# Rework of the load-completion semaphores for the transposed adjacency and the self-edge rows

A Trainium2 kernel in raw Bass, reviewed for correctness before it was run.

## The reference

~~~python
import numpy as np
import jax
import jax.numpy as jnp
def _softmax(x, axis=-1):
    return jax.nn.softmax(x, axis=axis)
def _gelu(x):
    return jax.nn.gelu(x, approximate=True)
def _silu(x):
    return jax.nn.silu(x)
def _sigmoid(x):
    return jax.nn.sigmoid(x)
def _layernorm(x, axis=-1, eps=1e-05):
    m = jnp.mean(x, axis=axis, keepdims=True)
    v = jnp.var(x, axis=axis, keepdims=True)
    return (x - m) / jnp.sqrt(v + eps)
def _scatter_add(tgt, idx, src, axis=0):
    return tgt.at[idx].add(src)
def _segment_sum(src, seg, n):
    return jax.ops.segment_sum(src, seg, n)
kernel_name = 'mk_adj_resnorm_d2_adj_r2_1e5351'
def setup_inputs(seed: int=0):
    np.random.seed(seed)
    _w = jnp.asarray
    def _rec_inputs():
        import jax
        import jax.numpy as jnp
        _gk = jax.random.key(seed)
        x = -0.003407 + 1.001 * jax.random.normal(jax.random.fold_in(_gk, 1), (512, 128), jnp.float32)
        _a = jax.random.bernoulli(jax.random.fold_in(_gk, 2), 0.03125, (512, 512))
        _a = jnp.logical_or(_a, jnp.swapaxes(_a, -1, -2))
        _a = jnp.logical_or(_a, jnp.eye(512, dtype=bool))
        adj = _a.astype(jnp.int32)
        return (x, adj)
    x, adj = _rec_inputs()
    def _L0_gnn_setup():
        import jax, jax.numpy as jnp
        import numpy as np
        N = 512
        H = 128
        key = jax.random.key(seed)
        k1, k2, k3, k4, k5, k6, k7 = jax.random.split(key, 7)
        s = 1.0 / np.sqrt(H)
        node_features = jax.random.normal(k1, (N, H), dtype=jnp.float32)
        adjacency_matrix = jax.random.randint(k2, (N, N), 0, 2, dtype=jnp.int32)
        edge_table = jax.random.normal(k3, (N * N, H), dtype=jnp.float32)
        w_ih = jax.random.uniform(k4, (3 * H, H), minval=-s, maxval=s, dtype=jnp.float32)
        w_hh = jax.random.uniform(k5, (3 * H, H), minval=-s, maxval=s, dtype=jnp.float32)
        b_ih = jax.random.uniform(k6, (3 * H,), minval=-s, maxval=s, dtype=jnp.float32)
        b_hh = jax.random.uniform(k7, (3 * H,), minval=-s, maxval=s, dtype=jnp.float32)
        return {'node_features': node_features, 'adjacency_matrix': adjacency_matrix, 'edge_table': edge_table, 'w_ih': w_ih, 'w_hh': w_hh, 'b_ih': b_ih, 'b_hh': b_hh}
    _L0_gnn_all = _L0_gnn_setup()
    _L0_gnn_in = {k: v for k, v in _L0_gnn_all.items() if k in ('edge_table', 'w_ih', 'w_hh', 'b_ih', 'b_hh')}
    del _L0_gnn_all
    def _L1_gnn_setup():
        import jax, jax.numpy as jnp
        import numpy as np
        N = 6144
        IN_DIM = 128
        OUT_DIM = 128
        LR_SLOPE = 0.01
        NEG_INF = -9e+16
        key = jax.random.key(seed)
        k1, k2, k3, k4 = jax.random.split(key, 4)
        emb_mat = jax.random.normal(k1, (N, IN_DIM), dtype=jnp.float32)
        adj_mat = jax.random.randint(k2, (N, N), 0, 2, dtype=jnp.int32)
        W = jax.random.normal(k3, (OUT_DIM, IN_DIM), dtype=jnp.float32) * (2.0 / (IN_DIM + OUT_DIM)) ** 0.5
        a = jax.random.normal(k4, (2 * OUT_DIM, 1), dtype=jnp.float32) * (2.0 / (2 * OUT_DIM + 1)) ** 0.5
        return {'emb_mat': emb_mat, 'adj_mat': adj_mat, 'W': W, 'a': a}
    _L1_gnn_all = _L1_gnn_setup()
    _L1_gnn_in = {k: v for k, v in _L1_gnn_all.items() if k in ('W', 'a')}
    del _L1_gnn_all
    return {'x': x, 'adj': adj, 'L0_gnn_edge_table': _L0_gnn_in['edge_table'], 'L0_gnn_w_ih': _L0_gnn_in['w_ih'], 'L0_gnn_w_hh': _L0_gnn_in['w_hh'], 'L0_gnn_b_ih': _L0_gnn_in['b_ih'], 'L0_gnn_b_hh': _L0_gnn_in['b_hh'], 'L1_gnn_W': _L1_gnn_in['W'], 'L1_gnn_a': _L1_gnn_in['a']}
def reference(x, adj, L0_gnn_edge_table, L0_gnn_w_ih, L0_gnn_w_hh, L0_gnn_b_ih, L0_gnn_b_hh, L1_gnn_W, L1_gnn_a):
    import jax
    import jax.numpy as jnp
    def _L0_gnn_ref(node_features, adjacency_matrix, edge_table, w_ih, w_hh, b_ih, b_hh):
        import jax, jax.numpy as jnp
        import numpy as np
        N = 512
        H = 128
        n, h = node_features.shape
        T = edge_table.reshape(n, n, h)
        adj = adjacency_matrix.astype(node_features.dtype)
        agg = jnp.einsum('ij,jh,ijh->ih', adj, node_features, T)
        gi = agg @ w_ih.T + b_ih
        gh = node_features @ w_hh.T + b_hh
        ir, iz, in_ = jnp.split(gi, 3, axis=-1)
        hr, hz, hn = jnp.split(gh, 3, axis=-1)
        r = jax.nn.sigmoid(ir + hr)
        z = jax.nn.sigmoid(iz + hz)
        nn_ = jnp.tanh(in_ + r * hn)
        return (1.0 - z) * nn_ + z * node_features
    def _L1_gnn_ref(emb_mat, adj_mat, W, a):
        import jax, jax.numpy as jnp
        import numpy as np
        N = 6144
        IN_DIM = 128
        OUT_DIM = 128
        LR_SLOPE = 0.01
        NEG_INF = -9e+16
        out_dim = W.shape[0]
        e_new = emb_mat @ W.T
        a1 = a[:out_dim, :]
        a2 = a[out_dim:, :]
        source_scores = e_new @ a1
        target_scores = e_new @ a2
        e = source_scores + target_scores.T
        e = jax.nn.leaky_relu(e, negative_slope=LR_SLOPE)
        e = jnp.where(adj_mat > 0, e, NEG_INF)
        attention = jax.nn.softmax(e, axis=-1)
        e_transf = attention @ e_new
        return jax.nn.relu(e_transf)
    x = _layernorm(x + _L0_gnn_ref(x, adj, L0_gnn_edge_table, L0_gnn_w_ih, L0_gnn_w_hh, L0_gnn_b_ih, L0_gnn_b_hh), axis=-1)
    x = _layernorm(x + _L1_gnn_ref(x, adj, L1_gnn_W, L1_gnn_a), axis=-1)
    return x
_drawn_inputs = setup_inputs
def setup_inputs(seed=0):
    import zlib
    import numpy as np
    out = dict(_drawn_inputs(seed))
    spreads = {}
    factors = {'L0_gnn_b_ih': 4.982, 'L0_gnn_b_hh': 6.916}
    for name, (base, spread) in spreads.items():
        noise = np.random.default_rng([zlib.crc32(name.encode()), seed]).standard_normal(out[name].shape)
        drawn = base * np.exp(spread * noise) if base else spread * noise
        out[name] = jnp.asarray(drawn.astype(out[name].dtype))
    for name, factor in factors.items():
        out[name] = (out[name] * factor).astype(out[name].dtype)
    return out
~~~

## The kernel before

This version failed with a semaphore race:

~~~text
SemaphoreRace: DVE (I-647) waits for semaphore $100 adj_in0 >= 16, which can be met by SP (I-52) (incremented it to 16) and also by SP (I-53) (incremented it to 32): on hardware the wait may pass after either.
~~~

Parts that the change does not touch are left out, as marked.

~~~python
from contextlib import ExitStack
import concourse.bass as bass
from concourse import mybir
F32 = mybir.dt.float32
BF16 = mybir.dt.bfloat16
F16 = mybir.dt.float16
I32 = mybir.dt.int32
U32 = mybir.dt.uint32
ALU = mybir.AluOpType
ACT = mybir.ActivationFunctionType
P = 128
TOP = 8
SPLIT = 2
CAP_A = 8
FACTS = 2
HALVES = 2
DENSE = 128
BLOCK = 2
QUAD = 4
STRIP = 32
BATCH = 4
SINGLES = 3
SORTED_TILES = ((0, 32, 6), (32, 32, 4), (64, 64, 7), (128, 128, 10), (256, 128, 7), (384, 128, 4))
ROW_BUFFERS = 8
HOT_BUFFERS = 4
DENSE_BUFFERS = 10
EPS = 1e-5
MASKED = -9e16
LEAST = -3e38
QUAD_PACE = 13, 10
ORDER_STEP = 1
PERM_STEP = 3
SORT_STEPS = (3, 5, 8, 10, 12, 14)
B_ROUND_STEPS = (4, 5, 6, 7, 8, 9, 10, 11, 12, 13, 15)
SORT_X_STEPS = (6, 7)
FACTS_STEP = 8
OWN_STEP = 5
CENTRE_STEP = 4
BOUND_STEPS = (10, 11, 13, 15)
RING_BYTES = 2048
OPEN_STEPS = (18, 26)
WARM = (19, 4)
def resgnn_kernel(nc, x, xT, adj, adjT, own, own_T, T, w_ihT, w_hhT, b_ihT, b_hhT, W, WT, aT, out):
    N, H = x.shape
    TILES = N // P
    SPARSE = N - DENSE
    PART = SPARSE // SPLIT
    PARTS = TILES * SPLIT
    BLOCKS = DENSE // BLOCK
    QUADS = DENSE // QUAD
    GROUPS = QUADS // QUAD
    QUAD_BLOCKS = QUAD // BLOCK
    PART_BATCHES = CAP_A // BATCH
    assert H == P and GROUPS * QUAD * QUAD == DENSE and T.shape[0] == N * N
    S_TILES = len(SORTED_TILES)
    COPIES = [P // ranks for _, ranks, _ in SORTED_TILES]
    SLOTS = [slots for _, _, slots in SORTED_TILES]
    TAKEN = [COPIES[u] * SLOTS[u] for u in range(S_TILES)]
    ROUNDS = [-(-TAKEN[u] // TOP) for u in range(S_TILES)]
# ... lines 60 to 62 left out
    B_BATCHES = [(u, SLOT_0[u] + k, min(BATCH, SLOTS[u] - k)) for u in range(S_TILES - 1)
# ... lines 64 to 67 left out
    A_ALL = PARTS * PART_BATCHES
    ALL = A_ALL + len(B_BATCHES)
    QUAD_STEPS = [min(g for g in range(ALL) if g * QUAD_PACE[0] // QUAD_PACE[1] > m) for m in range(QUADS)]
    def size(g):
        return BATCH if g < A_ALL else B_BATCHES[g - A_ALL][2]
    def arrived(g):
        return sum(16 * size(b) for b in range(g % ROW_BUFFERS, g + 1, ROW_BUFFERS))
    with ExitStack() as ctx:
        def sb(name, shape, dt=F32):
            return ctx.enter_context(nc.sbuf_tensor(name, shape, dt))
        def sem(name):
            return ctx.enter_context(nc.semaphore(name))
        def bank(name):
            return ctx.enter_context(nc.psum_tensor(name, [P, 512], F32))
# ... lines 82 to 87 left out
        own_at = sb("own_at", [P, TILES])
        own_idx = sb("own_idx", [P, 1], I32)
        own_key = sb("own_key", [P, TILES, SPARSE])
        adj_own = sb("adj_own", [P, TILES], I32)
        own_f = sb("own_f", [P, TILES])
        own_row = sb("own_row", [P, TILES, H])
        row_off = sb("row_off", [P, TILES])
        neg_half = sb("neg_half", [P, TILES])
        x_facts = sb("x_facts", [P, TILES, H + FACTS])
        adj_j = sb("adj_j", [P, TILES, N], I32)
        adj_i = sb("adj_i", [P, TILES, N], I32)
        x_t = sb("x_t", [P, N])
# ... lines 100 to 109 left out
        dense_out = sb("dense_out", [P, 2, H])
        key = sb("key", [P, PARTS, PART])
        key_h = sb("key_h", [P, TILES, SPARSE], F16)
        perm_h = sb("perm_h", [P, TILES, S_TILES * P], F16)
# ... lines 114 to 150 left out
        one_z = sb("one_z", [P, N])
        n_part = sb("n_part", [P, N])
        stats = sb("stats", [P, TILES, 6])
        moments = sb("moments", [P, TILES, 2])
        var_eps = sb("var_eps", [P, TILES])
        rstd = sb("rstd", [P, TILES])
        shift2 = sb("shift2", [P, TILES])
        stats2 = sb("stats2", [P, TILES, 6])
        moments2 = sb("moments2", [P, TILES, 2])
        var_eps2 = sb("var_eps2", [P, TILES])
        rstd2 = sb("rstd2", [P, TILES])
        x1 = sb("x1", [P, TILES, H])
        bound = sb("bound", [P, TILES, N])
        e_ext = sb("e_ext", [P, TILES, H + 2])
        target_diag = sb("target_diag", [P, TILES, P])
        score, leaky, masked = adj_f, scratch, perm[:, :, 0:N]
        top_score = sb("top_score", [P, TILES])
        neg_top = sb("neg_top", [P, TILES])
        prob = t_dense[:, 0:2, :, :].rearrange("p a b n -> p (a b) n")
        prob_sum = sb("prob_sum", [P, TILES])
        prob_t = t_dense[:, 2:4, :, :].rearrange("p a b (c i) -> p (a b) c i", i=P)
        x1_scaled = sb("x1_scaled", [P, TILES, H])
        eps_scaled = sb("eps_scaled", [P, TILES])
        y2 = t_dense[:, 4, 0, :].rearrange("p (t h) -> p t h", h=H)
        out_sb = t_dense[:, 4, 1, :].rearrange("p (t h) -> p t h", h=H)
        ps_agg, ps_key, ps_x, ps_sx, ps_a, ps_b, ps_r, ps_z = (
            bank(f"ps_{n}") for n in ("agg", "key", "x", "sx", "a", "b", "r", "z"))
        SORTED_BANKS = (ps_sx, ps_b)
        DENSE_BANKS = (ps_r, ps_z)
        R_BANKS = (ps_r, ps_a)
        Z_BANKS = (ps_z, ps_x)
        N_BANKS = (ps_sx, ps_b)
        Y_PLACES = ((ps_agg, 0), (ps_agg, 1), (ps_r, 0), (ps_r, 1))
        E_BANKS = (ps_key, ps_z)
        ps_t = ps_sx
        PROB_BANKS = (ps_b, ps_a, ps_x, ps_z)
        OUT_BANKS = (ps_agg, ps_r, ps_key, ps_sx)
        adj_in = [sem(f"adj_in{c}") for c in range(TILES)]
        x_in, adj_i_in, gru_in, att_in = (sem(n) for n in ("x_in", "adj_i_in", "gru_in", "att_in"))
        key_made, consts_ready, ident_zero, taken_ready = (
            sem(n) for n in ("key_made", "consts_ready", "ident_zero", "taken_ready"))
        own_key_ready, own_idx_ready, slots_ready, own_in, own_f_ready, own_made = (
            sem(n) for n in ("own_key_ready", "own_idx_ready", "slots_ready", "own_in", "own_f_ready", "own_made"))
        key_in_psum, x_in_psum = sem("key_in_psum"), sem("x_in_psum")
        key_ready, top_ready, idx_ready = (sem(n) for n in ("key_ready", "top_ready", "idx_ready"))
        gathered = [sem(f"gathered{b}") for b in range(ROW_BUFFERS)]
        hot_apart, hot_made, made, added = (sem(n) for n in ("hot_apart", "hot_made", "made", "added"))
        dense_in = [sem(f"dense_in{b}") for b in range(DENSE_BUFFERS)]
        adj_d_zero, adj_d_ready, dense_made, dense_done, dense_copied, dense_folded = (
            sem(n) for n in ("adj_d_zero", "adj_d_ready", "dense_made", "dense_done", "dense_copied", "dense_folded"))
        counted, odd_ready, leaves_ready, order_ready, neg_order_ready = (
            sem(n) for n in ("counted", "odd_ready", "leaves_ready", "order_ready", "neg_order_ready"))
        diag_ready, order_spread, ranked, rank_key_ready, perm_ready = (
            sem(n) for n in ("diag_ready", "order_spread", "ranked", "rank_key_ready", "perm_ready"))
        facts_ready, x_sorted, key_h_ready, perm_h_ready, key_sorted = (
            sem(n) for n in ("facts_ready", "x_sorted", "key_h_ready", "perm_h_ready", "key_sorted"))
        s_facts_ready, spare_ready, most_ready, left_ready = (
            sem(n) for n in ("s_facts_ready", "spare_ready", "most_ready", "left_ready"))
        replaced, s_top_ready, s_sel_ready, s_row_ready = (
            sem(n) for n in ("replaced", "s_top_ready", "s_sel_ready", "s_row_ready"))
        c_adj_ready, c_turn, c_in, c_made, c_left = (
            sem(n) for n in ("c_adj_ready", "c_turn", "c_in", "c_made", "c_left"))
        bias_sum, bias_ready, hn_done, hn_ready, agg_done, agg_copied, gates_done = (
            sem(n) for n in ("bias_sum", "bias_ready", "hn_done", "hn_ready", "agg_done", "agg_copied", "gates_done"))
        tanh_r, tanh_z, r_hn, n_sum, n_ready, x_part_ready, one_z_ready, n_part_ready = (
            sem(n) for n in ("tanh_r", "tanh_z", "r_hn", "n_sum", "n_ready", "x_part_ready", "one_z_ready",
                             "n_part_ready"))
        y_turned, stats_ready, moments_ready, var_ready, rstd_ready, shift2_ready = (
            sem(n) for n in ("y_turned", "stats_ready", "moments_ready", "var_ready", "rstd_ready", "shift2_ready"))
        x1_ready = sem("x1_ready")
        att_done, att_ready, centre_ready, centred, w_ext_ready, bound_ready = (
            sem(n) for n in ("att_done", "att_ready", "centre_ready", "centred", "w_ext_ready", "bound_ready"))
        e_done, e_ready, target_diag_ready, target_done, score_ready, leaky_ready, top_score_ready, neg_top_ready = (
            sem(n) for n in ("e_done", "e_ready", "target_diag_ready", "target_done", "score_ready", "leaky_ready",
                             "top_score_ready", "neg_top_ready"))
        prob_ready, prob_turned, prob_t_ready, prob_t_by_dve, mixed, scaled = (
            sem(n) for n in ("prob_ready", "prob_turned", "prob_t_ready", "prob_t_by_dve", "mixed", "scaled"))
        y2_ready, stats2_ready, moments2_ready, var2_ready, rstd2_ready, out_ready, last_out_ready, stored = (
            sem(n) for n in ("y2_ready", "stats2_ready", "moments2_ready", "var2_ready", "rstd2_ready",
                             "out_ready", "last_out_ready", "stored"))
        CONSTS = 4
        def sorted_x(t, n=H, to=0):
            return SORTED_BANKS[t // 3][:, (t % 3) * (H + FACTS) + to:(t % 3) * (H + FACTS) + to + n]
        def half_of(h):
            return slice(h * (N // 2), (h + 1) * (N // 2))
        def extended(t, first, n):
            at = t % 2 * (H + 2) + first
            return E_BANKS[t // 2][:, at:at + n]
        def y_rows(t):
            bank, place = Y_PLACES[t]
            return bank[:, place * P:(place + 1) * P]
        block = ctx.enter_context(nc.Block())
        @block.sync
        def _(sp):
            adjT_v = adjT.rearrange("(p c) i -> p c i", c=TILES)
            T_v = T.rearrange("(i p c) h -> p i (c h)", p=P, c=TILES)
            def load_dense(k):
                if k >= DENSE_BUFFERS:
                    sp.wait_ge(dense_done, k - DENSE_BUFFERS + 1)
                i = SPARSE + k * BLOCK
                sp.dma_start(t_dense[:, k % DENSE_BUFFERS, :, :], T_v[:, i:i + BLOCK, :]).then_inc(
                    dense_in[k % DENSE_BUFFERS], 16)
            sp.dma_start(adj_j[:, 0, 0:PART], adjT_v[:, 0, 0:PART]).then_inc(adj_in[0], 16)
            sp.dma_start(adj_j[:, 0, PART:N], adjT_v[:, 0, PART:N]).then_inc(adj_in[0], 16)
            sp.dma_start(x_facts[:, :, 0:H], x.rearrange("(p c) h -> p c h", c=TILES)).then_inc(x_in, 16)
            for c in range(1, TILES):
                sp.dma_start(adj_j[:, c, :], adjT_v[:, c, :]).then_inc(adj_in[c], 16)
            for k in range(2 * QUAD_BLOCKS):
                load_dense(k)
            for to, of in ((x_t, xT), (w_ih, w_ihT), (w_hh, w_hhT), (b_ih, b_ihT), (b_hh, b_hhT)):
                sp.dma_start(to[:, :], of).then_inc(gru_in, 16)
            for k in range(2 * QUAD_BLOCKS, 4 * QUAD_BLOCKS):
                load_dense(k)
            for to, of in ((w_att[:, :], W), (w_ext[:, 0:H], WT), (a_att[:, :], aT)):
                sp.dma_start(to, of).then_inc(att_in, 16)
            sp.dma_start(adj_own[:, :], own).then_inc(own_in, 16)
            sp.dma_start(own_row[:, 1:TILES, :], own_T.rearrange("(p c) h -> p c h", c=TILES)[:, 1:TILES, :]).then_inc(own_in, 16)
            for k in range(4 * QUAD_BLOCKS, 8 * QUAD_BLOCKS):
                load_dense(k)
            sp.dma_start(adj_i[:, :, :], adj.rearrange("(c p) j -> p c j", p=P)).then_inc(adj_i_in, 16)
            for k in range(8 * QUAD_BLOCKS, BLOCKS):
                load_dense(k)
            sp.wait_ge(left_ready, 1)
            some_left = sp.value_load(left[0:1, 0:1], min_val=0, max_val=1)
            sp.wait_ge(dense_done, BLOCKS)
            with sp.If(some_left > 0):
                with sp.Fori(0, N, 1) as i:
                    sp.wait_ge(c_turn, i + 1)
                    sp.dma_start(t_dense[:, 0, 0:1, :], T_v[:, bass.ds(i, 1), :]).then_inc(c_in, 16)
            out_v = out.rearrange("(c p) h -> c p h", p=P)
            for t in range(TILES):
                if t < TILES - 1:
                    sp.wait_ge(out_ready, t + 1)
                else:
                    sp.wait_ge(last_out_ready, 1)
                sp.dma_start(out_v[t], out_sb[:, t, :]).then_inc(stored, 16)
            sp.wait_ge(stored, 16 * TILES)
        @block.gpsimd
        def _(pool):
            pool.iota(node_key[:, :], [[-1, N]], base=SPARSE, channel_multiplier=0,
                      allow_small_or_imprecise_dtypes=True).then_inc(key_made, 1)
            pool.iota(row_off[:, :], [[1, TILES]], base=N * SPARSE, channel_multiplier=TILES,
                      allow_small_or_imprecise_dtypes=True).then_inc(key_made, 1)
            pool.iota(own_at[:, :], [[-1, TILES]], base=SPARSE, channel_multiplier=-TILES,
                      allow_small_or_imprecise_dtypes=True).then_inc(key_made, 1)
            pool.iota(own_idx[:, :], [[0, 1]], base=0, channel_multiplier=TILES * (N + 1)).then_inc(own_idx_ready, 1)
            pool.memset(ident[:, :], 0.0).then_inc(ident_zero, 1)
            pool.memset(ones[:, :], 1.0).then_inc(consts_ready, 1)
            pool.memset(zeros[:, :], 0.0).then_inc(consts_ready, 1)
            pool.memset(neg_half[:, :], -0.5).then_inc(consts_ready, 1)
            pool.wait_ge(ident_zero, 1)
            pool.affine_select(out=ident[:, :], in_=ident[:, :], compare_op=ALU.not_equal, fill=1.0, base=0,
                               pattern=[[-1, P]], channel_multiplier=1).then_inc(consts_ready, 1)
            pool.wait_ge(consts_ready, CONSTS)
            def gather(to, at):
                return pool.indirect_dma_start(to, None, T, bass.IndirectOffsetOnAxis(ap=at, axis=0))
            pool.wait_ge(own_idx_ready, 1)
            gather(own_row[:, 0, :], own_idx[:, 0:1]).then_inc(own_in, 16)
            def gather_batch(g, at):
                if g >= ROW_BUFFERS:
                    pool.wait_ge(added, g - ROW_BUFFERS + 1)
                for k in range(size(g)):
                    gather(rows[:, g % ROW_BUFFERS, k, :], at(k)).then_inc(gathered[g % ROW_BUFFERS], 16)
            for part in range(PARTS):
                pool.wait_ge(idx_ready, part + 1)
                for q in range(PART_BATCHES):
                    gather_batch(part * PART_BATCHES + q,
                                 lambda k: idx[:, part, q * BATCH + k:q * BATCH + k + 1])
            for j, (u, first, n) in enumerate(B_BATCHES):
                pool.wait_ge(s_row_ready, u + 1)
                gather_batch(A_ALL + j, lambda k: s_row[:, first + k:first + k + 1])
            pool.drain()
            for h in range(HALVES):
                half = half_of(h)
                pool.wait_ge(tanh_z, h + 1)
                pool.tensor_scalar(one_z[:, half], th_z[:, half], -1.0, 1.0, ALU.mult, ALU.add).then_inc(one_z_ready, 1)
            for u in range(2):
                pair = slice(2 * u, 2 * u + 2)
                pool.wait_ge(var_ready, u + 1)
                pool.tensor_tensor(rstd[:, pair], var_eps[:, pair], neg_half[:, pair], ALU.pow).then_inc(rstd_ready, 1)
            def scale_by_sum(t):
                pool.wait_ge(prob_ready, t + 1)
                pool.wait_ge(x1_ready, t + 1)
                pool.tensor_scalar(x1_scaled[:, t, :], x1[:, t, :], prob_sum[:, t:t + 1], None, ALU.mult).then_inc(
                    scaled, 1)
                pool.tensor_scalar(eps_scaled[:, t:t + 1], prob_sum[:, t:t + 1], prob_sum[:, t:t + 1], EPS,
                                   ALU.mult, ALU.mult).then_inc(scaled, 1)
            for t in range(TILES):
                scale_by_sum(t)
            for t in range(TILES):
                pool.wait_ge(var2_ready, t + 1)
                pool.tensor_tensor(rstd2[:, t:t + 1], var_eps2[:, t:t + 1], neg_half[:, 0:1], ALU.pow).then_inc(
                    rstd2_ready, 1)
                if t < TILES - 1:
                    pool.wait_ge(rstd2_ready, t + 1)
                    pool.tensor_scalar(shift2[:, t:t + 1], moments2[:, t, 0:1], rstd2[:, t:t + 1], -1.0,
                                       ALU.mult, ALU.mult).then_inc(shift2_ready, 1)
        @block.vector
        def _(dve):
            def times_key(to, adjacency, keys):
                return dve.scalar_tensor_tensor(out=to, in0=adjacency, scalar=1.0, in1=keys,
                                                op0=ALU.is_equal, op1=ALU.mult)
            def row_index(to, of, offset):
                return dve.tensor_scalar(to, of, -float(N), offset, ALU.mult, ALU.add)
            def leave_own(c):
                dve.scalar_tensor_tensor(out=own_key[:, c, :], in0=node_key[:, 0:SPARSE], scalar=own_at[:, c:c + 1],
                                         in1=node_key[:, 0:SPARSE], op0=ALU.not_equal,
                                         op1=ALU.mult).then_inc(own_key_ready, 1)
            def times_own():
                dve.wait_ge(own_in, 48)
                dve.tensor_copy(own_f[:, :], adj_own[:, :]).then_inc(own_f_ready, 1)
                dve.wait_ge(own_f_ready, 1)
                for c in range(TILES):
                    dve.scalar_tensor_tensor(out=own_row[:, c, :], in0=own_row[:, c, :], scalar=own_f[:, c:c + 1],
                                             in1=x_facts[:, c, 0:H], op0=ALU.mult, op1=ALU.mult).then_inc(own_made, 1)
            def find_a(part):
                c, q = part // SPLIT, part % SPLIT
                columns = slice(q * PART, (q + 1) * PART)
                dve.wait_ge(own_key_ready, c + 1)
                times_key(key[:, part, :], adj_j[:, c, columns], own_key[:, c, columns]).then_inc(key_ready, 1)
                dve.wait_ge(key_ready, part + 1)
                dve.max(top[:, part, :], key[:, part, :]).then_inc(top_ready, 1)
                dve.wait_ge(top_ready, part + 1)
                row_index(idx[:, part, :], top[:, part, 0:CAP_A], row_off[:, c:c + 1]).then_inc(idx_ready, 1)
            def times_x_dense(k):
                b = k % DENSE_BUFFERS
                dve.wait_ge(x_in_psum, 1)
                dve.wait_ge(dense_in[b], 16 * (k // DENSE_BUFFERS + 1))
                dve.tensor_tensor(t_dense[:, b, :, :], t_dense[:, b, :, :],
                                  ps_x[:, :].unsqueeze(1).to_broadcast([P, BLOCK, TILES * H]),
                                  ALU.mult).then_inc(dense_made, 1)
            def times_x(buffer, n, features):
                return dve.tensor_tensor(rows[:, buffer, 0:n, :], rows[:, buffer, 0:n, :],
                                         features.unsqueeze(1).to_broadcast([P, n, H]), ALU.mult)
            def drop_a(part):
                c, q = part // SPLIT, part % SPLIT
                columns = slice(q * PART, (q + 1) * PART)
                dve.scalar_tensor_tensor(out=key_h[:, c, columns], in0=key[:, part, :],
                                         scalar=top[:, part, CAP_A - 1:CAP_A], in1=key[:, part, :],
                                         op0=ALU.is_lt, op1=ALU.mult).then_inc(key_h_ready, 1)
            def order_sources():
                dve.wait_ge(counted, 2 * TILES)
                dve.tensor_scalar(odd[:, :], odd_sum[:, :], SPARSE / 4 + 0.5, float(N), ALU.is_gt,
                                  ALU.mult).then_inc(odd_ready, 1)
                dve.wait_ge(odd_ready, 1)
                dve.tensor_tensor(leaves[:, :], count[:, :], odd[:, :], ALU.add).then_inc(leaves_ready, 1)
                dve.wait_ge(leaves_ready, 1)
                dve.scalar_tensor_tensor(out=order_key[:, :], in0=leaves[:, :], scalar=float(N), in1=row_off[:, :],
# ... lines 399 to 424 left out
                dve.wait_ge(most_ready, 1)
                dve.tensor_scalar(left[:, :], most[:, :], 0.0, None, ALU.is_gt).then_inc(left_ready, 1)
            def find_b(r):
                u = max(u for u in range(S_TILES) if ROUND_0[u] <= r)
                if r == ROUND_0[u]:
                    dve.wait_ge(key_sorted, u + 1)
                    keys = ps_a[:, 0:SPARSE]
                else:
                    dve.wait_ge(replaced, r - u)
                    keys = s_key[:, :]
                dve.max(s_top[:, r, :], keys).then_inc(s_top_ready, 1)
                dve.wait_ge(s_top_ready, r + 1)
                if r != ROUND_0[u] + ROUNDS[u] - 1:
                    dve.match_replace(s_key[:, :], s_top[:, r, :], keys, 0.0).then_inc(replaced, 1)
                    return
                found = s_top[:, :, :].rearrange("p r k -> p (r k)")
                slots = slice(SLOT_0[u], SLOT_0[u] + SLOTS[u])
                for q in range(COPIES[u]):
                    place = slice(q * P // COPIES[u], (q + 1) * P // COPIES[u])
                    of = ROUND_0[u] * TOP + q
                    dve.tensor_copy(s_sel[place, slots],
                                    found[place, of:of + (SLOTS[u] - 1) * COPIES[u] + 1:COPIES[u]]).then_inc(
                        s_sel_ready, 1)
            def rows_b(u):
                slots = slice(SLOT_0[u], SLOT_0[u] + SLOTS[u])
                dve.wait_ge(s_facts_ready, 2)
                dve.wait_ge(s_sel_ready, sum(COPIES[:u + 1]))
                row_index(s_row[:, slots], s_sel[:, slots], s_facts[:, u, 0:1]).then_inc(s_row_ready, 1)
            for u in range(S_TILES):
                dve.memset(taken[:, u:u + 1], float(TAKEN[u])).then_inc(taken_ready, 1)
            dve.memset(adj_d[:, :, :, :], 0.0).then_inc(adj_d_zero, 1)
            dve.wait_ge(key_made, 3)
            leave_own(0)
            leave_own(1)
            for part in range(PARTS):
                if part == SPLIT:
                    leave_own(2)
                    leave_own(3)
                dve.wait_ge(adj_in[part // SPLIT], 32 if part == 1 else 16)
                find_a(part)
            for part in range(PARTS):
                drop_a(part)
            for g in range(ALL):
                if g == PERM_STEP:
                    make_perm()
                if g == OWN_STEP:
                    times_own()
                if g == FACTS_STEP:
                    take_facts()
                for m in range(QUADS):
                    if g == QUAD_STEPS[m]:
                        for k in range(m * QUAD_BLOCKS, (m + 1) * QUAD_BLOCKS):
                            times_x_dense(k)
                for r in range(sum(ROUNDS)):
                    if g == B_ROUND_STEPS[r]:
                        find_b(r)
                for u in range(S_TILES):
                    if g == max(FACTS_STEP, B_ROUND_STEPS[ROUND_0[u] + ROUNDS[u] - 1]):
                        rows_b(u)
                if g == ORDER_STEP:
                    order_sources()
                dve.wait_ge(gathered[g % ROW_BUFFERS], arrived(g))
                if g < A_ALL:
                    c = g // (SPLIT * PART_BATCHES)
                    dve.wait_ge(x_in_psum, 1)
                    times_x(g % ROW_BUFFERS, BATCH, ps_x[:, c * H:(c + 1) * H]).then_inc(made, 1)
                else:
                    u, first, n = B_BATCHES[g - A_ALL]
                    times_x(g % ROW_BUFFERS, n, sorted_x(u)).then_inc(made, 1)
            dve.wait_ge(left_ready, 1)
            some_left = dve.value_load(left[0:1, 0:1], min_val=0, max_val=1)
            with dve.If(some_left > 0):
                dve.wait_ge(dense_done, BLOCKS)
                dve.wait_ge(added, ALL)
                dve.memset(c_key[:, :], float(SPARSE)).then_inc(c_turn, 1)
                for c in range(TILES):
                    dve.tensor_copy(adj_f[:, c, :], adj_j[:, c, :]).then_inc(c_adj_ready, 1)
                dve.wait_ge(c_adj_ready, TILES)
                with dve.Fori(0, N, 1) as i:
# ... lines 504 to 613 left out
            dve.wait_ge(rstd2_ready, t + 1)
            dve.tensor_scalar(out_sb[:, t, :], y2[:, t, :], moments2[:, t, 0:1], rstd2[:, t:t + 1],
                              ALU.subtract, ALU.mult).then_inc(last_out_ready, 1)
        @block.scalar
        def _(act):
            act.wait_ge(key_made, 1)
            act.copy(ps_key[:, :], node_key[:, :]).then_inc(key_in_psum, 1)
            for u, (rank, ranks, _) in enumerate(SORTED_TILES):
                act.copy(slot_key[:, u * P:(u + 1) * P].rearrange("p (q r) -> p q r", r=ranks),
                         node_key[:, rank:rank + ranks].unsqueeze(1).to_broadcast([P, COPIES[u], ranks])).then_inc(
                    slots_ready, 1)
            act.wait_ge(x_in, 16)
            act.copy(ps_x[:, :].rearrange("p (c h) -> p c h", h=H), x_facts[:, :, 0:H]).then_inc(x_in_psum, 1)
            act.wait_ge(consts_ready, CONSTS)
            def hots(g):
                if g >= HOT_BUFFERS:
                    act.wait_ge(added, g - HOT_BUFFERS + 1)
                b, n = g % HOT_BUFFERS, size(g)
                act.wait_ge(key_in_psum, 1)
                if g < A_ALL:
                    part, first = g // PART_BATCHES, g % PART_BATCHES * BATCH
                    columns = slice((part % SPLIT) * PART, (part % SPLIT + 1) * PART)
                    tops = top[:, part, first:first + n]
                    act.wait_ge(top_ready, part + 1)
                else:
                    u, first, n = B_BATCHES[g - A_ALL]
                    columns = slice(0, SPARSE)
                    tops = s_sel[:, first:first + n]
                    act.wait_ge(s_sel_ready, sum(COPIES[:u + 1]))
                width = columns.stop - columns.start
                for k in range(n):
                    last = act.activation(hot[:, b, k, 0:width], ps_key[:, columns], ACT.Abs,
                                          bias=tops[:, k:k + 1], scale=-1.0)
                last.then_inc(hot_apart, 1)
                act.wait_ge(hot_apart, g + 1)
                act.activation(hot[:, b, 0:n, 0:width], hot[:, b, 0:n, 0:width], ACT.Relu, bias=ones[:, 0:1],
                               scale=-1.0).then_inc(hot_made, 1)
            def odd_values(c):
                act.wait_ge(adj_in[c], 32 if c == 0 else 16)
                act.activation(adj_f[:, c, 0:SPARSE], adj_j[:, c, 0:SPARSE], ACT.Square, bias=neg_half[:, 0:1],
                               accum_out=odd_sum[:, c:c + 1]).then_inc(counted, 1)
            def count_edges(c):
                act.wait_ge(key_h_ready, SPLIT * (c + 1))
                act.activation(scratch[:, c, 0:SPARSE], key_h[:, c, :], ACT.Sign,
                               accum_out=count[:, c:c + 1]).then_inc(counted, 1)
            def dense_columns():
                for c in range(TILES):
                    act.wait_ge(adj_in[c], 32 if c == 0 else 16)
                act.wait_ge(adj_d_zero, 1)
                for m in range(QUAD):
                    act.copy(adj_d[:, :, :, m].rearrange("p c (g m i) -> p c g m i", m=QUAD, i=QUAD)[:, :, :, m, :],
                             adj_j[:, :, SPARSE:N].rearrange("p c (g m i) -> p c g m i", m=QUAD, i=QUAD)[:, :, :, m, :]
                             ).then_inc(adj_d_ready, 1)
            def halve_perm():
                for c in range(TILES):
                    act.wait_ge(perm_ready, c + 1)
                    act.copy(perm_h[:, c, :], perm[:, c, :]).then_inc(perm_h_ready, 1)
            def spread_order():
                act.wait_ge(order_ready, 1)
                for c in range(TILES):
                    act.mul(diag[:, c, :], ident[:, :], order_key[:, c:c + 1]).then_inc(diag_ready, 1)
            def rank():
                act.wait_ge(neg_order_ready, 1)
                act.wait_ge(order_spread, 1)
                act.wait_ge(counted, 2 * TILES)
                for c in range(TILES):
                    act.activation(scratch[:, c, :], ps_a[:, :], ACT.Sign, bias=neg_order[:, c:c + 1],
                                   accum_out=rank_sum[:, c:c + 1]).then_inc(ranked, 1)
            def node_gates():
                act.wait_ge(gru_in, 16 * 5)
                for g in range(2):
                    act.activation(b_rz[:, g:g + 1], b_ih[:, g:g + 1], ACT.Identity,
                                   bias=b_hh[:, g:g + 1]).then_inc(bias_sum, 1)
                act.wait_ge(bias_sum, 2)
                act.mul(b_rz[:, :], b_rz[:, :], 0.5).then_inc(bias_ready, 1)
                act.mul(b_hn[:, :], b_hh[:, 2:3], 0.5).then_inc(bias_ready, 1)
                act.wait_ge(hn_done, 1)
                act.wait_ge(bias_ready, 2)
                act.activation(hn_half[:, :], ps_z[:, :], ACT.Identity, bias=b_hn[:, 0:1], scale=0.5).then_inc(hn_ready, 1)
                act.wait_ge(att_in, 16 * 3)
                act.wait_ge(att_done, 1)
                act.copy(w_ext[:, H:H + 2], ps_b[:, 0:2]).then_inc(att_ready, 1)
                act.activation(centre[:, :], ident[:, :], ACT.Copy, bias=-1.0 / H).then_inc(centre_ready, 1)
            def centre_weights():
                act.wait_ge(centred, 1)
                act.copy(w_ext[:, :], ps_b[:, 0:H + 2]).then_inc(w_ext_ready, 1)
# ... lines 700 to 712 left out
            for g in range(ALL):
# ... lines 714 to 732 left out
                for group in range(GROUPS):
                    if g == QUAD_STEPS[(group + 1) * QUAD - 1] + (3 if group < GROUPS - 1 else 2):
                        copy_dense(group)
            act.wait_ge(agg_done, 1)
# ... lines 737 to 785 left out
        def _(pe):
# ... lines 787 to 809 left out
            def wait_key_taken(u):
                if ROUNDS[u] == 1:
                    pe.wait_ge(s_top_ready, ROUND_0[u] + 1)
                else:
                    pe.wait_ge(replaced, ROUND_0[u] - u + 1)
            def sort_key(t):
# ... lines 816 to 855 left out
            def open_high_gate(gate):
                if gate == 0:
                    wait_key_taken(S_TILES - 1)
                else:
                    pe.wait_ge(made, A_ALL)
                    pe.wait_ge(dense_made, BLOCKS)
                open_gate(gate, 1)
            def add_own():
                n = SPARSE // TILES
                pe.wait_ge(own_made, TILES)
                for c in range(TILES):
                    pe.matmul(ps_agg[:, c:SPARSE:TILES], own_row[:, c, :], ident[:, 0:n], start=False, stop=False,
                              skip_group_check=True)
            for g in range(ALL):
# ... lines 870 to 889 left out
                for group in range(GROUPS):
                    if g == QUAD_STEPS[(group + 1) * QUAD - 1] + (4 if group < GROUPS - 1 else 3):
                        fold_dense(group)
                        if group == GROUPS - 1:
# ... lines 894 to 898 left out
                if g < A_ALL:
                    part = g // PART_BATCHES % SPLIT
                    columns = slice(part * PART, (part + 1) * PART)
                else:
                    columns = slice(0, SPARSE)
                pe.wait_ge(hot_made, g + 1)
# ... lines 905 to 964 left out
            def mix(t, first=0, last=TILES):
                if t == 2:
                    pe.wait_ge(prob_t_by_dve, 1)
                else:
                    pe.wait_ge(prob_t_ready, min(t, 2) + 1)
                for c in range(first, last):
# ... lines 971 to 987 left out
def kernel(x, adj, L0_gnn_edge_table, L0_gnn_w_ih, L0_gnn_w_hh, L0_gnn_b_ih, L0_gnn_b_hh, L1_gnn_W, L1_gnn_a):
# ... lines 989 to 993 left out
    H = x.shape[1]
# ... lines 995 to 1013 left out
    for name, value in laid.items():
        value = np.ascontiguousarray(value)
        arrays[f"in_{name}"] = value
        args[name] = nc.dram_tensor(f"in_{name}", value.shape, mybir.dt.from_np(value.dtype),
                                    kind="ExternalInput").ap()
    args["out"] = nc.dram_tensor("out_x", x.shape, F32, kind="ExternalOutput").ap()
# ... lines 1020 to 1022 left out
~~~

## The change

The kernel loads the first adjacency tile in two pieces so that the vector engine can start its search for edges early. This change gives the first piece its own semaphore, `adj_first_in`, so a wait for that piece can be met by that piece alone. The indirect gather of self-edge rows likewise gets `own_gathered`, apart from the two SP loads that count on `own_in`. Every wait on the old totals is rewritten to the new totals.

~~~diff
--- before.py
+++ after.py
@@ -185,8 +185,9 @@
         ps_t = ps_sx
         PROB_BANKS = (ps_b, ps_a, ps_x, ps_z)
         OUT_BANKS = (ps_agg, ps_r, ps_key, ps_sx)
         adj_in = [sem(f"adj_in{c}") for c in range(TILES)]
+        adj_first_in, own_gathered = sem("adj_first_in"), sem("own_gathered")
         x_in, adj_i_in, gru_in, att_in = (sem(n) for n in ("x_in", "adj_i_in", "gru_in", "att_in"))
         key_made, consts_ready, ident_zero, taken_ready = (
             sem(n) for n in ("key_made", "consts_ready", "ident_zero", "taken_ready"))
         own_key_ready, own_idx_ready, slots_ready, own_in, own_f_ready, own_made = (
@@ -249,9 +250,9 @@
                     sp.wait_ge(dense_done, k - DENSE_BUFFERS + 1)
                 i = SPARSE + k * BLOCK
                 sp.dma_start(t_dense[:, k % DENSE_BUFFERS, :, :], T_v[:, i:i + BLOCK, :]).then_inc(
                     dense_in[k % DENSE_BUFFERS], 16)
-            sp.dma_start(adj_j[:, 0, 0:PART], adjT_v[:, 0, 0:PART]).then_inc(adj_in[0], 16)
+            sp.dma_start(adj_j[:, 0, 0:PART], adjT_v[:, 0, 0:PART]).then_inc(adj_first_in, 16)
             sp.dma_start(adj_j[:, 0, PART:N], adjT_v[:, 0, PART:N]).then_inc(adj_in[0], 16)
             sp.dma_start(x_facts[:, :, 0:H], x.rearrange("(p c) h -> p c h", c=TILES)).then_inc(x_in, 16)
             for c in range(1, TILES):
                 sp.dma_start(adj_j[:, c, :], adjT_v[:, c, :]).then_inc(adj_in[c], 16)
@@ -304,9 +305,9 @@
             pool.wait_ge(consts_ready, CONSTS)
             def gather(to, at):
                 return pool.indirect_dma_start(to, None, T, bass.IndirectOffsetOnAxis(ap=at, axis=0))
             pool.wait_ge(own_idx_ready, 1)
-            gather(own_row[:, 0, :], own_idx[:, 0:1]).then_inc(own_in, 16)
+            gather(own_row[:, 0, :], own_idx[:, 0:1]).then_inc(own_gathered, 16)
             def gather_batch(g, at):
                 if g >= ROW_BUFFERS:
                     pool.wait_ge(added, g - ROW_BUFFERS + 1)
                 for k in range(size(g)):
@@ -356,9 +357,10 @@
                 dve.scalar_tensor_tensor(out=own_key[:, c, :], in0=node_key[:, 0:SPARSE], scalar=own_at[:, c:c + 1],
                                          in1=node_key[:, 0:SPARSE], op0=ALU.not_equal,
                                          op1=ALU.mult).then_inc(own_key_ready, 1)
             def times_own():
-                dve.wait_ge(own_in, 48)
+                dve.wait_ge(own_gathered, 16)
+                dve.wait_ge(own_in, 32)
                 dve.tensor_copy(own_f[:, :], adj_own[:, :]).then_inc(own_f_ready, 1)
                 dve.wait_ge(own_f_ready, 1)
                 for c in range(TILES):
                     dve.scalar_tensor_tensor(out=own_row[:, c, :], in0=own_row[:, c, :], scalar=own_f[:, c:c + 1],
@@ -459,9 +461,9 @@
             for part in range(PARTS):
                 if part == SPLIT:
                     leave_own(2)
                     leave_own(3)
-                dve.wait_ge(adj_in[part // SPLIT], 32 if part == 1 else 16)
+                dve.wait_ge(adj_first_in if part == 0 else adj_in[part // SPLIT], 16)
                 find_a(part)
             for part in range(PARTS):
                 drop_a(part)
             for g in range(ALL):
@@ -648,18 +650,19 @@
                 act.wait_ge(hot_apart, g + 1)
                 act.activation(hot[:, b, 0:n, 0:width], hot[:, b, 0:n, 0:width], ACT.Relu, bias=ones[:, 0:1],
                                scale=-1.0).then_inc(hot_made, 1)
             def odd_values(c):
-                act.wait_ge(adj_in[c], 32 if c == 0 else 16)
+                act.wait_ge(adj_first_in, 16)
+                act.wait_ge(adj_in[c], 16)
                 act.activation(adj_f[:, c, 0:SPARSE], adj_j[:, c, 0:SPARSE], ACT.Square, bias=neg_half[:, 0:1],
                                accum_out=odd_sum[:, c:c + 1]).then_inc(counted, 1)
             def count_edges(c):
                 act.wait_ge(key_h_ready, SPLIT * (c + 1))
                 act.activation(scratch[:, c, 0:SPARSE], key_h[:, c, :], ACT.Sign,
                                accum_out=count[:, c:c + 1]).then_inc(counted, 1)
             def dense_columns():
                 for c in range(TILES):
-                    act.wait_ge(adj_in[c], 32 if c == 0 else 16)
+                    act.wait_ge(adj_in[c], 16)
                 act.wait_ge(adj_d_zero, 1)
                 for m in range(QUAD):
                     act.copy(adj_d[:, :, :, m].rearrange("p c (g m i) -> p c g m i", m=QUAD, i=QUAD)[:, :, :, m, :],
                              adj_j[:, :, SPARSE:N].rearrange("p c (g m i) -> p c g m i", m=QUAD, i=QUAD)[:, :, :, m, :]
~~~

## The check

The check is the build for the chip, then a run in the instruction-level simulator with its race detector on. The run must end, and the outputs must be finite and agree with the reference within bounds. The ways it can end:

A. it passes
B. a data race: two accesses to the same memory (SBUF, PSUM or DRAM) that nothing orders, a PSUM bank conflict among them
C. a semaphore race: a wait that different increments can meet, or an increment or clear that is not ordered with a wait and can change what the wait sees
D. deadlock or hang: instructions wait on each other for ever, whether the build finds the cycle, the simulator stops, or the run times out
E. NaN or inf turns up in an output or on the way
F. wrong values: finite, but they differ from the reference by more than the check allows
G. a read of memory that was never written or still holds another tile's data, or an access out of bounds
H. the build refuses the kernel: no space, an operand or instruction that the hardware rules do not allow, or a check of the builder such as low-precision accumulation
I. the chip stops the program with an error

## The review, before the run

**The reported race.** Two SP loads added 16 each to `adj_in[0]`, and DVE waited for 16. The Trainium skill's page "DMA: Bandwidth & Descriptors" says completion is not FIFO per issuing engine, so either load could meet that wait. Now `adj_j[:, 0, 0:PART]` counts on `adj_first_in` and `adj_j[:, 0, PART:N]` on `adj_in[0]`. Each receives one increment of 16 in the whole program, so a wait for 16 has one cause.

**Readers of adj_j**, with N = 512, SPARSE = 384, PART = 192:
- `find_a(0)` reads columns 0:192 of tile 0 and waits for `adj_first_in`.
- `find_a(1)` reads 192:384 and waits for `adj_in[0]` at 16, which is the second load. Parts 2 to 7 wait for `adj_in[1..3]`, one load each. The conditional expression binds as the first argument, with 16 as the second.
- `odd_values(c)` reads 0:384. It waits for `adj_first_in` and `adj_in[c]`, so both pieces of tile 0 are covered.
- `dense_columns` reads only `SPARSE:N` = 384:512. For tile 0 that lies inside the second piece, so dropping the 32 and not waiting for `adj_first_in` is correct.
- The leftover branch copies all of `adj_j` on DVE, after DVE has passed all five load waits.

**Self-edge rows.** `own_in` now receives two SP increments, for `adj_own` and `own_row[:, 1:TILES]`, and is waited at 32, the full total. `own_gathered` receives one increment and is waited at 16. Together they cover everything the old 48 did. The gather writes `own_row[:, 0, :]`, disjoint from the SP load. Its index tile is ordered by `own_idx_ready`. `x_facts` is ordered for DVE through `x_in`, then ACT's `x_in_psum`, on which DVE has already waited in step 0.

**Deadlock.** Both own loads are issued after dense loads 0 to 7, and only load 10 onward waits for `dense_done`. The gather needs only Pool's own constants. So `times_own` at step 5 cannot wait on itself. No shown wait still asks for `adj_in[0] >= 32` or `own_in >= 48`. The omitted parts could hold one, but no shown consumer suggests it: PE takes own rows through `own_made`, and the shown `adj_i_in` serves the other adjacency layout.

**Other shared DMA semaphores:**
- `gathered[b]`: `arrived(g)` is the full sum for the buffer so far. The next batch in that buffer is issued after `added >= g - 7`. PE should raise that only after DVE's `made`, and so after DVE's wait.
- `dense_in[b]`: the wait is `16 * (k // 10 + 1)`, and reuse is held by `dense_done`.
- `gru_in` at 80, `att_in` at 48 and `stored` at 64 are full totals where shown.
- `x_in` and `adj_i_in` have one load each.

**Compute semaphores.** `key_made`, `consts_ready`, `counted` and `s_sel_ready` are each raised by one engine in the code shown. Pairs such as `prob_t_ready`/`prob_t_by_dve` and `out_ready`/`last_out_ready` are already kept apart by engine.

**Space.** The count goes from 129 named semaphores to 131. The error text puts `adj_in0` at $100. If allocation runs upward from there, the last is about $230, below the 256 the chip has. No SBUF or PSUM is added.

**Values.** No arithmetic, index or operand changes. `add_own` uses n = 96 columns per residue, and 4p + c < 384 for p < 96, which matches `own_key` leaving out those targets. Dense targets keep their self edge in the dense path.

**Least trust.** The old fault sat at nearly the first DVE load wait, so later waits may not have been examined in that run. A partial wait on `gru_in` or `att_in` in the omitted PE code would be the same kind of fault. The shown ACT code waits for full totals on both, which makes that unlikely. PSUM bank hand-overs late in the kernel (`ps_z`, `ps_b`, `ps_sx`) are partly omitted too, but the change does not touch them.

Chances: A 0.77, B 0.05, C 0.09, D 0.03, E 0.01, F 0.03, G 0.01, H 0.01, I 0.00.

Forecast: A.

## The result

The version passed the check. It also gave the right result on a Trainium2 chip.

## Why

**First adjacency tile.** The earlier run failed because two SP loads both added 16 to `adj_in[0]` while DVE waited for 16. The tool named SP (I-52) and SP (I-53) as alternative causes of that wait.

After the change the first piece ends with `.then_inc(adj_first_in, 16)` and the second with `.then_inc(adj_in[0], 16)`. Each semaphore gets one increment in the shown code, so a wait for 16 has one possible cause. The Trainium skill's page "DMA: Bandwidth & Descriptors" supplies the reason: loads from one issuing engine need not complete in order.

**Readers matched to pieces.** With N = 512, SPARSE = 384 and PART = 192, the pieces are columns 0:192 and 192:512.
- DVE waits by `dve.wait_ge(adj_first_in if part == 0 else adj_in[part // SPLIT], 16)`. Part 0 reads 0:192 and part 1 reads 192:384, so each waits for its own piece.
- `odd_values(0)` reads 0:384, which crosses the boundary. It takes both `act.wait_ge(adj_first_in, 16)` and `act.wait_ge(adj_in[c], 16)`. For c above 0 the first wait is redundant and harmless.
- `dense_columns` reads `SPARSE:N`, or 384:512, wholly inside the second piece. It needs only `adj_in[c]`.

**Self-edge rows.** The old wait was `dve.wait_ge(own_in, 48)`, the sum of two SP loads and one Pool gather. Now `own_in` reaches 32 from the two SP loads and is waited at 32. `own_gathered` reaches 16 from the gather and is waited at 16. Both waits stand before the first read of `adj_own` or `own_row`. The gather and the SP load write different slots of `own_row`, 0 and `1:TILES`.

**Progress.** The two `own_in` loads follow dense loads 0 to 7. A dense load waits on `dense_done` only from k = 10, so DVE's wait at step 5 does not hold up the loads it needs.

**Slips the change had to avoid (none of them run).**
- Leaving `32 if c == 0 else 16` in either ACT function would make ACT wait for ever, since `adj_in[0]` now stops at 16.
- Leaving 48 on `own_in` would hang DVE in the same way, since it stops at 32.
- Dropping the `adj_first_in` wait from `odd_values` would let ACT read columns 0:192 with no wait of its own on the load that writes them. Another wait, such as the one on `top_ready` in `hots`, may still order that read.

**Values and space.** No operand, index or arithmetic changes. Two semaphores are added, 129 to 131. The build accepted them, and the run gave correct outputs in the simulator and on the chip.

**What the evidence does not settle.** The failing run shows only the `adj_in0` race. A wait for 48 on `own_in` was already a wait for the full total, and no run has one half of the change without the other, so no run tells whether that half was needed to pass. Nor does a pass say whether the branch under `some_left > 0` was taken, so it is weak evidence for the `c_in` waits there.

## On a chip

The simulator's run leaves open in what order and how spread out the loads complete on hardware, where up to 16 DMA engines finish independently (the Trainium skill's DMA page). Here a chip run also gave the right result; it confirms the values of that run, while the safety of the load waits rests on whether each has one cause or asks for the total of every load that can have counted by then.

## The review in hindsight

The forecast was right. The step that decided it was matching each reader of `adj_j` to the columns it touches: "For tile 0 that lies inside the second piece, so dropping the 32 and not waiting for `adj_first_in` is correct." That closed the one place where a wait was removed without a visible substitute. The totals also held: one increment of 16 on `adj_first_in` and on `adj_in[0]`, 32 on `own_in`, 16 on `own_gathered`, with no shown wait left on the old sums.

The review rightly noted that the earlier run had stopped at an early wait and could hide later faults of the same kind. It kept 0.09 on C for that, and checked other shared DMA semaphores for waits below the full total. The pass shows no such fault in the run that was made.

One small gap is real. The review shows that the new self-edge waits cover everything the old 48 did, but does not say that 48 was already the full total, so that this half of the change answers no error shown.

## What to carry to other kernels

When several loads that may be in flight together count on one semaphore, a wait below their full total can be met by the wrong load; give each load that is awaited on its own a separate semaphore. When a semaphore is split, list every wait on the old one, set it to the new total, and match each reader's column range to the pieces, since a reader that crosses the boundary must be ordered after both loads. A detector that stops at the first race says nothing about later waits, so check the other shared semaphores in the same pass.
